# A change to a kernel

A Trainium2 kernel in Tile. Each change is traced through the code before it is run; then its result is given, and at the end why.

## The inputs

From the reference program:

~~~python
kernel_name = 'mk_adaln_ffn_d1_seqx_r2_fff9f0'
~~~

The reference program's inputs, by name, type and shape:

~~~text
x: float32 [4, 1024, 512]
cond_256: float32 [4, 128]
L0_cond_q_right: float32 [4, 128]
L0_cond_spectral_gate: float32 [1, 1, 1, 128]
L0_ffn_gate_w: float32 [8, 512]
L0_ffn_fc1_w: float32 [8, 2048, 512]
L0_ffn_fc1_b: float32 [8, 1, 2048]
L0_ffn_fc2_w: float32 [8, 2048, 512]
L0_ffn_fc2_b: float32 [8, 1, 512]
~~~

## The kernel

This version passes the check below.

~~~python
from contextlib import ExitStack
import concourse.bass as bass
import concourse.tile as tile
from concourse import mybir
from concourse.masks import make_identity, make_upper_triangular
from concourse._compat import with_exitstack
F32 = mybir.dt.float32
BF16 = mybir.dt.bfloat16
I32 = mybir.dt.int32
AF = mybir.ActivationFunctionType
ALU = mybir.AluOpType
AX = mybir.AxisListType
PSUM = bass.MemoryType.PSUM
P = 128
D = 512
NJ = 4
E = 8
K = 2
H = 2048
N = 4096
NT = N // P
CAP = K * (N // E)
NS = E * CAP // P
HALF = 512
HG = 256
NG = H // HG
NHC = H // P
EPS = 1e-8
SIGN_L = ((1, -1, -1, -1), (1, 1, -1, 1), (1, 1, 1, -1), (1, -1, 1, 1))
SIGN_R = ((1, 1, 1, 1), (-1, 1, -1, 1), (-1, 1, 1, -1), (-1, -1, 1, 1))
@with_exitstack
def kernel_body(
    ctx: ExitStack,
    tc: tile.TileContext,
    x: bass.AP,
    xt: bass.AP,
    quat: bass.AP,
    gw: bass.AP,
    b1: bass.AP,
    w1: bass.AP,
    w2: bass.AP,
    b2: bass.AP,
    out: bass.AP,
):
    nc = tc.nc
    V = nc.vector
    const = ctx.enter_context(tc.tile_pool(name="const", bufs=1))
    wpool = ctx.enter_context(tc.tile_pool(name="wpool", bufs=10))
    dram = ctx.enter_context(tc.tile_pool(name="dram", bufs=1, space=bass.MemoryType.DRAM))
    choice = dram.tile([N, 4], F32, name="choice")
    q_sb = const.tile([P, 9], F32, name="q_sb")
    gw_sb = const.tile([P, NJ, E], F32, name="gw_sb")
    b1_sb = const.tile([P, E, NHC], F32, name="b1_sb")
    nc.scalar.dma_start(q_sb, quat)
    nc.scalar.dma_start(gw_sb, gw)
    nc.scalar.dma_start(b1_sb, b1)
    ident = const.tile([P, P], F32, name="ident")
    make_identity(nc, ident)
    M = const.tile([P, NJ, NJ], F32, name="M")
    slot_tok = const.tile([P, NS], I32, name="slot_tok")
    slot_add = const.tile([P, NS], I32, name="slot_add")
    def load_w1(e):
        tiles = []
        for g in range(NG):
            t = wpool.tile([P, NJ, HG], F32, tag="w1", name=f"w1_{e}_{g}")
            nc.sync.dma_start(t, w1[e, g])
            tiles.append(t)
        return tiles
    def load_w2(e):
        tiles = []
        for g in range(NG):
            t = wpool.tile([P, 2, D], F32, tag="w2", name=f"w2_{e}_{g}")
            nc.sync.dma_start(
                t, w2[e, g * HG : (g + 1) * HG, :].rearrange("(c p) d -> p c d", p=P)
            )
            tiles.append(t)
        return tiles
    with ExitStack() as rctx:
        rp = rctx.enter_context(tc.tile_pool(name="rp", bufs=1))
        xp = rctx.enter_context(tc.tile_pool(name="xp", bufs=3))
        oh = rctx.enter_context(tc.tile_pool(name="oh", bufs=2))
        rps = rctx.enter_context(tc.tile_pool(name="rps", bufs=1, space=PSUM))
        upper = rp.tile([P, P], BF16, name="upper")
        make_upper_triangular(nc, upper, 1.0, diag=False)
        ones = rp.tile([P, P], BF16, name="ones")
        nc.gpsimd.memset(ones, 1.0)
        def iota(shape, pattern, base, mult, name):
            i = rp.tile(shape, I32, name=name + "_i")
            nc.gpsimd.iota(i, pattern=pattern, base=base, channel_multiplier=mult)
            f = rp.tile(shape, F32, name=name)
            V.tensor_copy(f, i)
            return f
        lane = iota([P, P], [[1, P]], 0, 0, "lane")
        part = iota([P, 1], [[1, 1]], 0, 1, "part")
        rev = iota([P, E], [[-1, E]], E, 0, "rev")
        blk0 = iota([P, E], [[CAP // P, E]], 0, 0, "blk0")
        tno = iota([P, K, NT], [[0, K], [1, NT]], 0, 0, "tno")
        place = iota([P, CAP // P], [[P, CAP // P]], 0, 1, "place")
        qs = q_sb[:, 0:8].rearrange("p (s c) -> p s c", s=2)
        sq = rp.tile([P, 2, NJ], F32, name="sq")
        V.tensor_tensor(sq, qs, qs, ALU.mult)
        ss = rp.tile([P, 2], F32, name="ss")
        V.tensor_reduce(ss, sq, AX.X, ALU.add)
        V.tensor_scalar(ss, ss, EPS, None, ALU.add)
        rt = rp.tile([P, 2], F32, name="rt")
        nc.scalar.activation(rt, ss, AF.Sqrt)
        rr = rp.tile([P, 2], F32, name="rr")
        V.reciprocal(rr, rt)
        rt2 = rp.tile([P, 2], F32, name="rt2")
        V.tensor_tensor(rt2, ss, rr, ALU.mult)
        V.tensor_tensor(rt2, rt2, rt, ALU.add)
        V.tensor_scalar(rt2, rt2, 0.5, None, ALU.mult)
        V.reciprocal(rr, rt2)
        qn = rp.tile([P, 2, NJ], F32, name="qn")
        V.tensor_tensor(qn, qs, rr.unsqueeze(2).to_broadcast([P, 2, NJ]), ALU.mult)
        L = rp.tile([P, NJ, NJ], F32, name="L")
        R = rp.tile([P, NJ, NJ], F32, name="R")
        for i in range(NJ):
            for k in range(NJ):
                c = i ^ k
                V.tensor_scalar(
                    L[:, i, k : k + 1], qn[:, 0, c : c + 1], float(SIGN_L[i][k]), None, ALU.mult
                )
                V.tensor_scalar(
                    R[:, i, k : k + 1],
                    qn[:, 1, c : c + 1],
                    q_sb[:, 8:9],
                    float(SIGN_R[i][k]),
                    ALU.mult,
                    ALU.mult,
                )
        for k in range(NJ):
            left = L[:, :, k : k + 1].to_broadcast([P, NJ, NJ])
            right = R[:, k : k + 1, :].to_broadcast([P, NJ, NJ])
            if k == 0:
                V.tensor_tensor(M, left, right, ALU.mult)
            else:
                t = rp.tile([P, NJ, NJ], F32, tag="mt", name=f"mt{k}")
                V.tensor_tensor(t, left, right, ALU.mult)
                V.tensor_tensor(M, M, t, ALU.add)
        G = rp.tile([P, NJ, E], F32, name="G")
        for i in range(NJ):
            left = M[:, i, :].unsqueeze(2).to_broadcast([P, NJ, E])
            right = gw_sb[:, i : i + 1, :].to_broadcast([P, NJ, E])
            if i == 0:
                V.tensor_tensor(G, left, right, ALU.mult)
            else:
                t = rp.tile([P, NJ, E], F32, tag="gt", name=f"gt{i}")
                V.tensor_tensor(t, left, right, ALU.mult)
                V.tensor_tensor(G, G, t, ALU.add)
        lg_ps = rps.tile([P, NT, E], F32, name="lg_ps")
        per = 512 // P
        for b in range(N // 512):
            xb = xp.tile([P, NJ, 512], F32, tag="xb", name=f"xb{b}")
            nc.sync.dma_start(xb, xt[b])
            for tt in range(per):
                for j in range(NJ):
                    nc.tensor.matmul(
                        lg_ps[:, b * per + tt, :],
                        lhsT=xb[:, j, tt * P : (tt + 1) * P],
                        rhs=G[:, j, :],
                        start=(j == 0),
                        stop=(j == NJ - 1),
                    )
        w1_t = load_w1(0)
        w2_t = load_w2(0)
        nc.sync.dma_start(out, x)
        TE = [P, NT, E]
        def over_e(a):
            return a.unsqueeze(2).to_broadcast(TE)
        mx = rp.tile([P, NT], F32, name="mx")
        V.tensor_reduce(mx, lg_ps, AX.X, ALU.max)
        sc = rp.tile(TE, F32, name="sc")
        V.tensor_tensor(sc, lg_ps, over_e(mx), ALU.subtract)
        nc.scalar.activation(sc, sc, AF.Exp)
        sm = rp.tile([P, NT], F32, name="sm")
        V.tensor_reduce(sm, sc, AX.X, ALU.add)
        V.reciprocal(sm, sm)
        V.tensor_tensor(sc, sc, over_e(sm), ALU.mult)
        mask = rp.tile([P, K, NT, E], BF16, name="mask")
        picked = rp.tile([P, NT, 4], F32, name="picked")
        top = rp.tile([P, K, NT], F32, name="top")
        revb = rev.unsqueeze(1).to_broadcast(TE)
        for j in range(K):
            V.tensor_reduce(top[:, j, :], sc, AX.X, ALU.max)
            eq = rp.tile(TE, F32, tag="eq", name=f"eq{j}")
            V.tensor_tensor(eq, sc, over_e(top[:, j, :]), ALU.is_equal)
            V.tensor_tensor(eq, eq, revb, ALU.mult)
            first = rp.tile([P, NT], F32, tag="first", name=f"first{j}")
            V.tensor_reduce(first, eq, AX.X, ALU.max)
            V.tensor_tensor(mask[:, j], revb, over_e(first), ALU.is_equal)
            nc.gpsimd.tensor_copy(picked[:, :, 2 + j], first)
            if j == 0:
                V.scalar_tensor_tensor(
                    sc.rearrange("p t e -> p (t e)"),
                    mask[:, j].rearrange("p t e -> p (t e)"),
                    -2.0,
                    sc.rearrange("p t e -> p (t e)"),
                    ALU.mult,
                    ALU.add,
                )
        den = rp.tile([P, NT], F32, name="den")
        V.tensor_tensor(den, top[:, 0, :], top[:, 1, :], ALU.add)
        V.reciprocal(den, den)
        for j in range(K):
            nc.gpsimd.tensor_tensor(picked[:, :, j], top[:, j, :], den, ALU.mult)
        nc.gpsimd.dma_start(choice.rearrange("(t p) c -> p t c", p=P), picked)
        KT = K * NT
        mask_f = mask.rearrange("p k t e -> p (k t e)")
        pre_ps = rps.tile([P, KT, E], F32, name="pre_ps")
        tot_ps = rps.tile([P, KT, E], F32, name="tot_ps")
        nc.tensor.matmul(
            tot_ps.rearrange("p n e -> p (n e)"), lhsT=ones, rhs=mask_f, start=True, stop=True
        )
        nc.tensor.matmul(
            pre_ps.rearrange("p n e -> p (n e)"), lhsT=upper, rhs=mask_f, start=True, stop=True
        )
        cum = rp.tile([P, KT, E], F32, tag="cum", bufs=2, name="cum0")
        V.memset(cum[:, 0:1, :], 0.0)
        V.tensor_copy(cum[:, 1:, :], tot_ps[:, : KT - 1, :])
        s = 1
        while s < KT:
            nxt = rp.tile([P, KT, E], F32, tag="cum", bufs=2, name=f"cum{s}")
            V.tensor_copy(nxt[:, :s, :], cum[:, :s, :])
            V.tensor_tensor(nxt[:, s:, :], cum[:, s:, :], cum[:, : KT - s, :], ALU.add)
            cum = nxt
            s *= 2
        count = rp.tile([P, E], F32, name="count")
        V.tensor_tensor(count, cum[:, KT - 1, :], tot_ps[:, KT - 1, :], ALU.add)
        rank = rp.tile([P, KT, E], F32, name="rank")
        V.tensor_tensor(rank, cum, pre_ps, ALU.add)
        mask_n = mask.rearrange("p k t e -> p (k t) e")
        V.tensor_tensor(rank, rank, mask_n, ALU.mult)
        loc = rp.tile([P, KT], F32, name="loc")
        V.tensor_reduce(loc, rank, AX.X, ALU.add)
        V.tensor_tensor(
            rank, mask_n, blk0.unsqueeze(1).to_broadcast([P, KT, E]), ALU.mult
        )
        hi = rp.tile([P, KT], F32, name="hi")
        V.tensor_reduce(hi, rank, AX.X, ALU.add)
        valid = rp.tile([P, KT], F32, name="valid")
        V.tensor_scalar(valid, loc, float(CAP), None, ALU.is_lt)
        loc_i = rp.tile([P, KT], I32, name="loc_i")
        V.tensor_copy(loc_i, loc)
        V.tensor_scalar(loc_i, loc_i, P - 1, None, ALU.bitwise_and)
        lo = rp.tile([P, KT], F32, name="lo")
        V.tensor_copy(lo, loc_i)
        up = rp.tile([P, KT], F32, name="up")
        V.tensor_tensor(up, loc, lo, ALU.subtract)
        V.scalar_tensor_tensor(hi, up, 1.0 / P, hi, ALU.mult, ALU.add)
        V.tensor_scalar(up, valid, -1000.0, 1000.0, ALU.mult, ALU.add)
        V.tensor_tensor(hi, hi, up, ALU.add)
        tok_ps = rps.tile([P, 2, NS], F32, name="tok_ps")
        CH = 16
        tno_f = tno.rearrange("p k t -> p (k t)")
        for c in range(KT // CH):
            cs = slice(c * CH, (c + 1) * CH)
            A = oh.tile([P, CH, P], BF16, tag="A", name=f"A{c}")
            V.tensor_tensor(
                A,
                lane.unsqueeze(1).to_broadcast([P, CH, P]),
                lo[:, cs].unsqueeze(2).to_broadcast([P, CH, P]),
                ALU.is_equal,
            )
            B = oh.tile([P, CH, NS], BF16, tag="B", name=f"B{c}")
            V.tensor_tensor(
                B,
                lane[:, :NS].unsqueeze(1).to_broadcast([P, CH, NS]),
                hi[:, cs].unsqueeze(2).to_broadcast([P, CH, NS]),
                ALU.is_equal,
            )
            W = oh.tile([P, CH, 2, NS], BF16, tag="W", name=f"W{c}")
            V.tensor_scalar(W[:, :, 0, :], B, part, None, ALU.mult)
            V.tensor_tensor(
                W[:, :, 1, :],
                B,
                tno_f[:, cs].unsqueeze(2).to_broadcast([P, CH, NS]),
                ALU.mult,
            )
            for i in range(CH):
                n = c * CH + i
                nc.tensor.matmul(
                    tok_ps.rearrange("p a s -> p (a s)"),
                    lhsT=A[:, i, :],
                    rhs=W[:, i].rearrange("p a s -> p (a s)"),
                    start=(n == 0),
                    stop=(n == KT - 1),
                )
        tok = rp.tile([P, 2, NS], F32, name="tok")
        V.tensor_copy(tok, tok_ps)
        tokf = rp.tile([P, NS], F32, name="tokf")
        V.scalar_tensor_tensor(tokf, tok[:, 1, :], float(P), tok[:, 0, :], ALU.mult, ALU.add)
        V.tensor_scalar(tokf, tokf, float(N - 1), None, ALU.min)
        V.tensor_copy(slot_tok, tokf)
        SE = [P, E, CAP // P]
        empty = rp.tile(SE, F32, name="empty")
        V.tensor_tensor(
            empty,
            place.unsqueeze(1).to_broadcast(SE),
            count.unsqueeze(2).to_broadcast(SE),
            ALU.is_ge,
        )
        use = rp.tile([P, NS], F32, name="use")
        V.scalar_tensor_tensor(
            use, empty.rearrange("p e s -> p (e s)"), float(N), tokf, ALU.mult, ALU.add
        )
        V.tensor_copy(slot_add, use)
    hp = ctx.enter_context(tc.tile_pool(name="hp", bufs=18))
    xdp = ctx.enter_context(tc.tile_pool(name="xdp", bufs=2))
    xgp = ctx.enter_context(tc.tile_pool(name="xgp", bufs=8))
    op = ctx.enter_context(tc.tile_pool(name="op", bufs=3))
    sp = ctx.enter_context(tc.tile_pool(name="sp", bufs=3))
    ps_x = ctx.enter_context(tc.tile_pool(name="ps_x", bufs=1, space=PSUM))
    ps_h = ctx.enter_context(tc.tile_pool(name="ps_h", bufs=2, space=PSUM))
    ps_o = ctx.enter_context(tc.tile_pool(name="ps_o", bufs=2, space=PSUM))
    NH = E * CAP // HALF
    PER = HALF // P
    def gather(n, src, tag):
        tiles = []
        for st in range(PER):
            t = xgp.tile([P, D], F32, tag=tag, name=f"{tag}_{n}_{st}")
            s = n * PER + st
            nc.gpsimd.indirect_dma_start(
                out=t,
                out_offset=None,
                in_=src,
                in_offset=bass.IndirectOffsetOnAxis(ap=slot_tok[:, s : s + 1], axis=0),
            )
            tiles.append(t)
        return tiles
    def weights(n):
        e = n // (CAP // HALF)
        c = sp.tile([P, PER, 4], F32, tag="c", name=f"c_{n}")
        for st in range(PER):
            s = n * PER + st
            nc.gpsimd.indirect_dma_start(
                out=c[:, st, :],
                out_offset=None,
                in_=choice,
                in_offset=bass.IndirectOffsetOnAxis(ap=slot_tok[:, s : s + 1], axis=0),
            )
        mine = sp.tile([P, PER, K], F32, tag="mine", name=f"mine_{n}")
        V.tensor_scalar(mine, c[:, :, K:], float(E - e), None, ALU.is_equal)
        V.tensor_tensor(mine, mine, c[:, :, :K], ALU.mult)
        w = sp.tile([P, PER], F32, tag="w", name=f"w_{n}")
        V.tensor_reduce(w, mine, AX.X, ALU.add)
        return w
    def rotate(n, xg):
        xps = []
        for j in range(NJ):
            t = ps_x.tile([P, HALF], F32, tag=f"xps{j}", name=f"xps_{n}_{j}")
            for st in range(PER):
                nc.tensor.transpose(
                    t[:, st * P : (st + 1) * P], xg[st][:, j * P : (j + 1) * P], ident
                )
            xps.append(t)
        xd = xdp.tile([P, NJ, HALF], F32, tag="xd", name=f"xd_{n}")
        for i in range(NJ):
            nc.scalar.activation(xd[:, i, :], xps[0], AF.Copy, scale=M[:, i, 0:1])
        for j in range(1, NJ):
            for i in range(NJ):
                V.scalar_tensor_tensor(
                    xd[:, i, :], xps[j], M[:, i, j : j + 1], xd[:, i, :], ALU.mult, ALU.add
                )
        return xd
    xg_cur = gather(0, x, "xg")
    xg_next = gather(1, x, "xg")
    xd = rotate(0, xg_cur)
    b2_sb = None
    for n in range(NH):
        e, half = divmod(n, CAP // HALF)
        if half == 0:
            b2_sb = op.tile([P, D], F32, tag="b2", bufs=2, name=f"b2_{e}")
            nc.gpsimd.dma_start(b2_sb, b2[e : e + 1, :].to_broadcast([P, D]))
        last = half == CAP // HALF - 1
        hT = []
        for hc in range(NHC):
            ph = ps_h.tile([P, HALF], F32, tag="ph", name=f"ph_{n}_{hc}")
            g, o = divmod(hc * P, HG)
            for c in range(NJ):
                nc.tensor.matmul(
                    ph,
                    lhsT=w1_t[g][:, c, o : o + P],
                    rhs=xd[:, c, :],
                    start=(c == 0),
                    stop=(c == NJ - 1),
                )
            h = hp.tile([P, HALF], F32, tag="h", name=f"h_{n}_{hc}")
            nc.scalar.activation(h, ph, AF.Relu, bias=b1_sb[:, e, hc : hc + 1])
            hT.append(h)
        if last and e + 1 < E:
            w1_t = load_w1(e + 1)
        if n + 1 < NH:
            xg_cur, xg_next = xg_next, (gather(n + 2, x, "xg") if n + 2 < NH else None)
            xd = rotate(n + 1, xg_cur)
        wgt = weights(n)
        xo = gather(n, out, "xo")
        for st in range(PER):
            po = ps_o.tile([P, D], F32, tag="po", name=f"po_{n}_{st}")
            for hc in range(NHC):
                nc.tensor.matmul(
                    po,
                    lhsT=hT[hc][:, st * P : (st + 1) * P],
                    rhs=w2_t[hc // 2][:, hc % 2, :],
                    start=(hc == 0),
                    stop=(hc == NHC - 1),
                )
            o_sb = op.tile([P, D], F32, tag="o", name=f"o_{n}_{st}")
            V.tensor_tensor(o_sb, po, b2_sb, ALU.add)
            V.scalar_tensor_tensor(o_sb, o_sb, wgt[:, st : st + 1], xo[st], ALU.mult, ALU.add)
            s = n * PER + st
            nc.gpsimd.indirect_dma_start(
                out=out,
                out_offset=bass.IndirectOffsetOnAxis(ap=slot_add[:, s : s + 1], axis=0),
                in_=o_sb,
                in_offset=None,
                bounds_check=N - 1,
                oob_is_err=False,
            )
        if last and e + 1 < E:
            w2_t = load_w2(e + 1)
def kernel(**inputs):
    import numpy as np
    import concourse.bacc as bacc
    from concourse.bass_utils import run_bass_kernel_spmd
    a = {k: np.asarray(v) for k, v in inputs.items()}
    x = np.ascontiguousarray(a["x"]).reshape(N, D)
    quat = np.concatenate(
        [
            a["cond_256"].T,
            a["L0_cond_q_right"].T,
            a["L0_cond_spectral_gate"].reshape(1, P).T,
        ],
        axis=1,
    )
    laid = {
        "x": x,
        "xt": x.reshape(N // 512, 512, NJ, P).transpose(0, 3, 2, 1),
        "quat": quat,
        "gw": a["L0_ffn_gate_w"].reshape(E, NJ, P).transpose(2, 1, 0),
        "b1": a["L0_ffn_fc1_b"].reshape(E, NHC, P).transpose(2, 0, 1),
        "w1": a["L0_ffn_fc1_w"].reshape(E, NG, HG, NJ, P).transpose(0, 1, 4, 3, 2),
        "w2": a["L0_ffn_fc2_w"],
        "b2": a["L0_ffn_fc2_b"].reshape(E, D),
    }
    nc = bacc.Bacc("TRN2", target_bir_lowering=False, num_devices=1)
    arrays, args = {}, []
    for name, v in laid.items():
        v = np.ascontiguousarray(v)
        arrays[f"in_{name}_dram"] = v
        args.append(
            nc.dram_tensor(
                f"in_{name}_dram", v.shape, mybir.dt.from_np(v.dtype), kind="ExternalInput"
            ).ap()
        )
    args.append(nc.dram_tensor("out_0_dram", (N, D), F32, kind="ExternalOutput").ap())
    with tile.TileContext(nc) as tc:
        kernel_body(tc, *args)
    r = run_bass_kernel_spmd(nc, [arrays], core_ids=[0])
    return r.results[0]["out_0_dram"].reshape(4, 1024, D)
~~~

## The check

Each version is built for the chip and then run in the instruction-level simulator with its race detector on. The run must end, and the outputs must be finite and agree with the reference within bounds. A version can fail by a data race, a semaphore race, a deadlock, NaN or inf, wrong values, a read of memory that it has not written, or a refusal by the build. The simulator fills memory that was never written with NaN and refuses most reads of bytes that still belong to an earlier tile. Tile gives a tile its slot at its first write; tiles of one tag take their slots in the order in which the code first writes them, while other ready work may be reordered; a deadlock over slots is found when the kernel is built. The race detector takes semaphore waits and drains, with what follows from them, as order. Queue order serves between TensorE's matmuls and transposes, except in the row-tile case below; on another engine it does not order a compute instruction's write after an earlier compute instruction's read, whatever the distance. It also counts as data races, when nothing orders them, two engines on one PSUM bank and 32-partition quadrant, reads included; two matmuls from different row tiles of one tiling mode into one bank and quadrant; and two Pool instructions in which different Q7 cores both read or both write the same 16 partitions, the cores being counted from each operand's start partition. A wait on an engine's compute instruction covers its earlier compute instructions. Most reads of SBUF or PSUM bytes last written under another tensor's name are refused, padding included.

## Change 1, to the kernel above

~~~diff
--- before.py
+++ after.py
@@ -22,9 +22,12 @@
 CAP = K * (N // E)
 NS = E * CAP // P
 HALF = 512
-HG = 256
-NG = H // HG
+PER = HALF // P
+NG = 4
+HG = H // NG
+HB = HG // 2
 NHC = H // P
+DB = D // 2
 EPS = 1e-8
 SIGN_L = ((1, -1, -1, -1), (1, 1, -1, 1), (1, 1, 1, -1), (1, -1, 1, 1))
 SIGN_R = ((1, 1, 1, 1), (-1, 1, -1, 1), (-1, 1, 1, -1), (-1, -1, 1, 1))
@@ -45,7 +48,8 @@
     nc = tc.nc
     V = nc.vector
     const = ctx.enter_context(tc.tile_pool(name="const", bufs=1))
-    wpool = ctx.enter_context(tc.tile_pool(name="wpool", bufs=10))
+    wpool = ctx.enter_context(tc.tile_pool(name="wpool", bufs=2))
+    wsum = ctx.enter_context(tc.tile_pool(name="wsum", bufs=1))
     dram = ctx.enter_context(tc.tile_pool(name="dram", bufs=1, space=bass.MemoryType.DRAM))
     choice = dram.tile([N, 4], F32, name="choice")
     q_sb = const.tile([P, 9], F32, name="q_sb")
@@ -59,22 +63,50 @@
     M = const.tile([P, NJ, NJ], F32, name="M")
     slot_tok = const.tile([P, NS], I32, name="slot_tok")
     slot_add = const.tile([P, NS], I32, name="slot_add")
-    def load_w1(e):
-        tiles = []
-        for g in range(NG):
-            t = wpool.tile([P, NJ, HG], F32, tag="w1", name=f"w1_{e}_{g}")
-            nc.sync.dma_start(t, w1[e, g])
-            tiles.append(t)
-        return tiles
-    def load_w2(e):
-        tiles = []
-        for g in range(NG):
-            t = wpool.tile([P, 2, D], F32, tag="w2", name=f"w2_{e}_{g}")
-            nc.sync.dma_start(
-                t, w2[e, g * HG : (g + 1) * HG, :].rearrange("(c p) d -> p c d", p=P)
-            )
-            tiles.append(t)
-        return tiles
+    def load_w1(k):
+        e, g = divmod(k, NG)
+        w = wpool.tile([P, 2, 2, 2, HB], F32, tag="w1", name=f"w1_{k}")
+        nc.sync.dma_start(w, w1[e, g])
+        return w
+    def load_w2(k):
+        e, g = divmod(k, NG)
+        w = wpool.tile([P, 2, 2, D], F32, tag="w2", name=f"w2_{k}")
+        nc.sync.dma_start(
+            w, w2[e, g * HG : (g + 1) * HG, :].rearrange("(a c p) d -> p a c d", p=P, c=2)
+        )
+        return w
+    def sums(pool, tag, k, shape, b11, b12, b21, b22, minus=False):
+        t = [pool.tile(shape, F32, tag=f"{tag}{i}", name=f"{tag}{i}_{k}") for i in range(4)]
+        G = nc.gpsimd
+        steps = [
+            lambda: G.tensor_tensor(t[0], b12, b11, ALU.subtract),
+            lambda: G.tensor_tensor(t[1], b22, t[0], ALU.subtract),
+            lambda: G.tensor_tensor(t[2], *((b12, b22) if minus else (b22, b12)), ALU.subtract),
+            lambda: G.tensor_tensor(t[3], b21, t[1], ALU.subtract),
+        ]
+        return [b11, b21, b22, t[3], t[0], t[1], t[2]], steps
+    def left1(k, w):
+        s = [wsum.tile([P, 2, HB], F32, tag=f"s{i}", name=f"s{i}_{k}") for i in range(4)]
+        G = nc.gpsimd
+        steps = [
+            lambda: G.tensor_tensor(s[0], w[:, 1, 0], w[:, 1, 1], ALU.add),
+            lambda: G.tensor_tensor(s[1], s[0], w[:, 0, 0], ALU.subtract),
+            lambda: G.tensor_tensor(s[2], w[:, 0, 0], w[:, 1, 0], ALU.subtract),
+            lambda: G.tensor_tensor(s[3], w[:, 0, 1], s[1], ALU.subtract),
+        ]
+        return [w[:, 0, 0], w[:, 0, 1], s[3], w[:, 1, 1], s[0], s[1], s[2]], steps
+    def right2(k, w):
+        return sums(
+            wsum,
+            "t",
+            k,
+            [P, 2, DB],
+            w[:, 0, :, :DB],
+            w[:, 0, :, DB:],
+            w[:, 1, :, :DB],
+            w[:, 1, :, DB:],
+            minus=True,
+        )
     with ExitStack() as rctx:
         rp = rctx.enter_context(tc.tile_pool(name="rp", bufs=1))
         xp = rctx.enter_context(tc.tile_pool(name="xp", bufs=3))
@@ -162,8 +194,11 @@
                         start=(j == 0),
                         stop=(j == NJ - 1),
                     )
-        w1_t = load_w1(0)
-        w2_t = load_w2(0)
+        w1_next, w2_next = load_w1(0), load_w2(0)
+        left_next, steps = left1(0, w1_next)
+        right_next, more = right2(0, w2_next)
+        for f in [*steps, *more]:
+            f()
         nc.sync.dma_start(out, x)
         TE = [P, NT, E]
         def over_e(a):
@@ -305,120 +340,324 @@
             use, empty.rearrange("p e s -> p (e s)"), float(N), tokf, ALU.mult, ALU.add
         )
         V.tensor_copy(slot_add, use)
-    hp = ctx.enter_context(tc.tile_pool(name="hp", bufs=18))
+    hp = ctx.enter_context(tc.tile_pool(name="hp", bufs=2))
+    up = ctx.enter_context(tc.tile_pool(name="up", bufs=2))
+    rp2 = ctx.enter_context(tc.tile_pool(name="rp2", bufs=1))
+    vp = ctx.enter_context(tc.tile_pool(name="vp", bufs=3))
     xdp = ctx.enter_context(tc.tile_pool(name="xdp", bufs=2))
-    xgp = ctx.enter_context(tc.tile_pool(name="xgp", bufs=8))
-    op = ctx.enter_context(tc.tile_pool(name="op", bufs=3))
-    sp = ctx.enter_context(tc.tile_pool(name="sp", bufs=3))
+    xtp = ctx.enter_context(tc.tile_pool(name="xtp", bufs=1))
+    xgp = ctx.enter_context(tc.tile_pool(name="xgp", bufs=4))
+    op = ctx.enter_context(tc.tile_pool(name="op", bufs=2))
+    ap = ctx.enter_context(tc.tile_pool(name="ap", bufs=1))
+    sp = ctx.enter_context(tc.tile_pool(name="sp", bufs=2))
     ps_x = ctx.enter_context(tc.tile_pool(name="ps_x", bufs=1, space=PSUM))
-    ps_h = ctx.enter_context(tc.tile_pool(name="ps_h", bufs=2, space=PSUM))
-    ps_o = ctx.enter_context(tc.tile_pool(name="ps_o", bufs=2, space=PSUM))
-    NH = E * CAP // HALF
-    PER = HALF // P
-    def gather(n, src, tag):
-        tiles = []
-        for st in range(PER):
-            t = xgp.tile([P, D], F32, tag=tag, name=f"{tag}_{n}_{st}")
-            s = n * PER + st
+    ps_1 = ctx.enter_context(tc.tile_pool(name="ps_1", bufs=2, space=PSUM))
+    ps_2 = ctx.enter_context(tc.tile_pool(name="ps_2", bufs=3, space=PSUM))
+    SLOTS = CAP // P
+    NK = E * NG
+    LAG = 2
+    def gather(e, tiles, src, tag):
+        out_tiles = []
+        for st in tiles:
+            t = xgp.tile([P, D], F32, tag=tag, name=f"{tag}_{e}_{st}")
+            s = e * SLOTS + st
             nc.gpsimd.indirect_dma_start(
                 out=t,
                 out_offset=None,
                 in_=src,
                 in_offset=bass.IndirectOffsetOnAxis(ap=slot_tok[:, s : s + 1], axis=0),
             )
-            tiles.append(t)
-        return tiles
-    def weights(n):
-        e = n // (CAP // HALF)
-        c = sp.tile([P, PER, 4], F32, tag="c", name=f"c_{n}")
-        for st in range(PER):
-            s = n * PER + st
+            out_tiles.append(t)
+        return out_tiles
+    def weights(e):
+        c = sp.tile([P, SLOTS, 4], F32, tag="c", name=f"c_{e}")
+        for st in range(SLOTS):
+            s = e * SLOTS + st
             nc.gpsimd.indirect_dma_start(
                 out=c[:, st, :],
                 out_offset=None,
                 in_=choice,
                 in_offset=bass.IndirectOffsetOnAxis(ap=slot_tok[:, s : s + 1], axis=0),
             )
-        mine = sp.tile([P, PER, K], F32, tag="mine", name=f"mine_{n}")
+        mine = sp.tile([P, SLOTS, K], F32, tag="mine", name=f"mine_{e}")
         V.tensor_scalar(mine, c[:, :, K:], float(E - e), None, ALU.is_equal)
         V.tensor_tensor(mine, mine, c[:, :, :K], ALU.mult)
-        w = sp.tile([P, PER], F32, tag="w", name=f"w_{n}")
+        w = sp.tile([P, SLOTS], F32, tag="w", name=f"w_{e}")
         V.tensor_reduce(w, mine, AX.X, ALU.add)
         return w
-    def rotate(n, xg):
-        xps = []
-        for j in range(NJ):
-            t = ps_x.tile([P, HALF], F32, tag=f"xps{j}", name=f"xps_{n}_{j}")
+    class Slots:
+        def __init__(self, e):
+            self.e = e
+            self.a = xdp.tile([P, NJ, HALF], F32, tag="xa", name=f"xa_{e}")
+            self.c = xtp.tile([P, 2, HALF], F32, tag="xc", name=f"xc_{e}")
+            self.b = xdp.tile([P, 2, HALF], F32, tag="xb", name=f"xb_{e}")
+            self.xg = {}
+        def gather(self, half):
+            self.xg[half] = gather(
+                self.e, range(half * PER, (half + 1) * PER), x, "xg"
+            )
+        def of(self, half, i):
+            return self.a[:, i] if half == 0 else (self.c[:, i] if i < 2 else self.b[:, i - 2])
+        def transposed(self, half, j, pool, tag):
+            t = pool.tile([P, HALF], F32, tag=tag, name=f"xps_{self.e}_{half}_{j}")
             for st in range(PER):
                 nc.tensor.transpose(
-                    t[:, st * P : (st + 1) * P], xg[st][:, j * P : (j + 1) * P], ident
+                    t[:, st * P : (st + 1) * P],
+                    self.xg[half][st][:, j * P : (j + 1) * P],
+                    ident,
                 )
-            xps.append(t)
-        xd = xdp.tile([P, NJ, HALF], F32, tag="xd", name=f"xd_{n}")
-        for i in range(NJ):
-            nc.scalar.activation(xd[:, i, :], xps[0], AF.Copy, scale=M[:, i, 0:1])
-        for j in range(1, NJ):
+            return t
+        def add(self, half, i, j, t):
+            to = self.of(half, i)
+            if j == 0:
+                nc.scalar.activation(to, t, AF.Copy, scale=M[:, i, 0:1])
+            else:
+                V.scalar_tensor_tensor(to, t, M[:, i, j : j + 1], to, ALU.mult, ALU.add)
+        def factors(self):
+            return sums(
+                xtp,
+                "x",
+                self.e,
+                [P, 2, HALF],
+                self.a[:, :2],
+                self.c,
+                self.a[:, 2:],
+                self.b,
+            )
+    background = []
+    def turn():
+        if background:
+            background.pop(0)()
+    def product1(out, m, factors, n, first):
+        for c in range(2):
+            nc.tensor.matmul(
+                out[:, m],
+                lhsT=factors[0][n][:, c, m * P : (m + 1) * P],
+                rhs=factors[1][n][:, c, :],
+                start=first and c == 0,
+                stop=c == 1,
+                skip_group_check=True,
+            )
+    def product2(out, st0, factors, n, first):
+        for m in range(2):
+            for c in range(2):
+                nc.tensor.matmul(
+                    out[:, m],
+                    lhsT=factors[0][n][:, c, (st0 + m) * P : (st0 + m + 1) * P],
+                    rhs=factors[1][n][:, c, :],
+                    start=first and m == 0 and c == 0,
+                    stop=c == 1,
+                    skip_group_check=True,
+                )
+    hidden = {}
+    def layer1(k, factors):
+        e, g = divmod(k, NG)
+        lo, hi = (b1_sb[:, e, g * 4 + 2 * a : g * 4 + 2 * a + 2] for a in range(2))
+        a = ps_1.tile([P, 2, HALF], F32, tag="p1", name=f"a1_{k}")
+        b = ps_1.tile([P, 2, HALF], F32, tag="p1", name=f"b1_{k}")
+        def new(pool, tag, name=None):
+            return pool.tile([P, 2, HALF], F32, tag=tag, name=f"{name or tag}_{k}")
+        def biased(to, m, bias, func=AF.Identity):
+            nc.scalar.activation(to[:, m], a[:, m], func, bias=bias[:, m : m + 1])
+        h11, h21, h22 = (new(hp, t) for t in ("h11", "h21", "h22"))
+        s1, s2, s3, s4 = (new(hp, t) for t in ("hs1", "hs2", "hs3", "hs4"))
+        hidden[k] = [h11, h21, s4, h22, s1, s2, s3]
+        u1 = new(up, "u", "u1")
+        for m in range(2):
+            product1(a, m, factors, 0, True)
+            biased(u1, m, lo)
+            yield
+        for m in range(2):
+            product1(b, m, factors, 1, True)
+            if m == 1:
+                V.tensor_tensor(h11, b, u1, ALU.add)
+                nc.scalar.activation(h11, h11, AF.Relu)
+            yield
+        u2 = new(up, "u", "u2")
+        for m in range(2):
+            product1(a, m, factors, 5, False)
+            biased(u2, m, lo)
+            yield
+        for m in range(2):
+            product1(b, m, factors, 4, True)
+            yield
+        u3 = new(up, "u", "u3")
+        for m in range(2):
+            product1(a, m, factors, 6, False)
+            biased(u3, m, hi)
+            if m == 1:
+                V.tensor_tensor(h22, b, u3, ALU.add)
+                nc.scalar.activation(h22, h22, AF.Relu)
+            yield
+        for m in range(2):
+            product1(a, m, factors, 3, False)
+            biased(h21, m, hi, AF.Relu)
+            yield
+        r12 = new(rp2, "r12")
+        for m in range(2):
+            product1(b, m, factors, 2, False)
+            if m == 1:
+                V.tensor_tensor(r12, b, u2, ALU.add)
+                background[:0] = [
+                    lambda: V.scalar_tensor_tensor(s1, r12, 0.0, h22, ALU.max, ALU.add),
+                    lambda: V.tensor_tensor(s2, s1, h11, ALU.subtract),
+                    lambda: V.scalar_tensor_tensor(s3, r12, 0.0, h11, ALU.max, ALU.subtract),
+                    lambda: V.tensor_tensor(s4, h21, s2, ALU.subtract),
+                ]
+            yield
+    def first_layers():
+        xs = Slots(0)
+        xs.gather(0)
+        for j in range(NJ):
+            t = xs.transposed(0, j, ps_2, "p2")
             for i in range(NJ):
-                V.scalar_tensor_tensor(
-                    xd[:, i, :], xps[j], M[:, i, j : j + 1], xd[:, i, :], ALU.mult, ALU.add
-                )
-        return xd
-    xg_cur = gather(0, x, "xg")
-    xg_next = gather(1, x, "xg")
-    xd = rotate(0, xg_cur)
-    b2_sb = None
-    for n in range(NH):
-        e, half = divmod(n, CAP // HALF)
-        if half == 0:
-            b2_sb = op.tile([P, D], F32, tag="b2", bufs=2, name=f"b2_{e}")
-            nc.gpsimd.dma_start(b2_sb, b2[e : e + 1, :].to_broadcast([P, D]))
-        last = half == CAP // HALF - 1
-        hT = []
-        for hc in range(NHC):
-            ph = ps_h.tile([P, HALF], F32, tag="ph", name=f"ph_{n}_{hc}")
-            g, o = divmod(hc * P, HG)
-            for c in range(NJ):
-                nc.tensor.matmul(
-                    ph,
-                    lhsT=w1_t[g][:, c, o : o + P],
-                    rhs=xd[:, c, :],
-                    start=(c == 0),
-                    stop=(c == NJ - 1),
-                )
-            h = hp.tile([P, HALF], F32, tag="h", name=f"h_{n}_{hc}")
-            nc.scalar.activation(h, ph, AF.Relu, bias=b1_sb[:, e, hc : hc + 1])
-            hT.append(h)
-        if last and e + 1 < E:
-            w1_t = load_w1(e + 1)
-        if n + 1 < NH:
-            xg_cur, xg_next = xg_next, (gather(n + 2, x, "xg") if n + 2 < NH else None)
-            xd = rotate(n + 1, xg_cur)
-        wgt = weights(n)
-        xo = gather(n, out, "xo")
-        for st in range(PER):
-            po = ps_o.tile([P, D], F32, tag="po", name=f"po_{n}_{st}")
-            for hc in range(NHC):
-                nc.tensor.matmul(
-                    po,
-                    lhsT=hT[hc][:, st * P : (st + 1) * P],
-                    rhs=w2_t[hc // 2][:, hc % 2, :],
-                    start=(hc == 0),
-                    stop=(hc == NHC - 1),
-                )
-            o_sb = op.tile([P, D], F32, tag="o", name=f"o_{n}_{st}")
-            V.tensor_tensor(o_sb, po, b2_sb, ALU.add)
-            V.scalar_tensor_tensor(o_sb, o_sb, wgt[:, st : st + 1], xo[st], ALU.mult, ALU.add)
-            s = n * PER + st
-            nc.gpsimd.indirect_dma_start(
-                out=out,
-                out_offset=bass.IndirectOffsetOnAxis(ap=slot_add[:, s : s + 1], axis=0),
-                in_=o_sb,
-                in_offset=None,
-                bounds_check=N - 1,
-                oob_is_err=False,
-            )
-        if last and e + 1 < E:
-            w2_t = load_w2(e + 1)
+                xs.add(0, i, j, t)
+        xs.gather(1)
+        xf, fill = xs.factors()
+        left_f, w1_t, w2_t = left_next, None, None
+        nxt = None
+        for k in range(NK):
+            e, g = divmod(k, NG)
+            if k + 1 < NK:
+                w1_t, w2_t = load_w1(k + 1), load_w2(k + 1)
+                left_n, steps = left1(k + 1, w1_t)
+                loaded[k + 1] = w2_t
+            else:
+                left_n, steps = None, []
+            if g == 0 and e + 1 < E:
+                nxt = Slots(e + 1)
+            if g == NG - 1 and e + 1 < E:
+                xf_n, fill_n = nxt.factors()
+                steps = [f for pair in zip(steps, fill_n) for f in pair]
+                per = 2
+            else:
+                per = 1
+            for i, _ in enumerate(layer1(k, (left_f, xf))):
+                if k == 0 and i in (0, 1, 2, 3):
+                    t = xs.transposed(1, i, ps_2, "p2")
+                    for c in range(NJ):
+                        xs.add(1, c, i, t)
+                    if i == 3:
+                        for f in fill:
+                            f()
+                if e + 1 < E and g < 2 and k > 0 or k == 0 and i > 5:
+                    half = g
+                    if i == (6 if k == 0 else 0):
+                        nxt.gather(half)
+                    if i in (6, 8, 10, 12):
+                        j = (i - 6) // 2
+                        while background:
+                            turn()
+                        t = nxt.transposed(half, j, ps_x, "xps")
+                        if j == 0:
+                            for c in range(NJ):
+                                nxt.add(half, c, j, t)
+                        else:
+                            background.extend(
+                                lambda n=nxt, c=c, j=j, t=t, half=half: n.add(half, c, j, t)
+                                for c in range(NJ)
+                            )
+                if i in (7, 8, 9, 13):
+                    for f in steps[:per]:
+                        f()
+                    steps = steps[per:]
+                yield
+            left_f = left_n
+            if g == NG - 1 and e + 1 < E:
+                xf = xf_n
+    loaded = {}
+    rights = {0: right_next}
+    def second_layers():
+        state = {}
+        def start(k, st0):
+            e, g = divmod(k, NG)
+            if g == 0 and st0 == 0:
+                state["acc"] = ap.tile([P, SLOTS, D], F32, tag="acc", name=f"acc_{e}")
+                b2_sb = op.tile([P, D], F32, tag="b2", bufs=1, name=f"b2_{e}")
+                nc.gpsimd.dma_start(b2_sb, b2[e : e + 1, :].to_broadcast([P, D]))
+                state["before"] = b2_sb.unsqueeze(1).to_broadcast([P, SLOTS, D])
+            if g == 1 and st0 == 0:
+                state["before"] = state["acc"]
+            a = ps_2.tile([P, 2, DB], F32, tag="p2", name=f"a2_{k}_{st0}")
+            v1 = vp.tile([P, 2, DB], F32, tag="v", name=f"v1_{k}_{st0}")
+            product2(a, st0, (hidden[k], rights[k]), 0, True)
+            V.tensor_tensor(v1, a, state["before"][:, st0 : st0 + 2, :DB], ALU.add)
+            return a, v1
+        units = [(k, st0) for k in range(NK) for st0 in range(0, PER, 2)]
+        a, v1 = start(0, 0)
+        yield
+        for n, (k, st0) in enumerate(units):
+            e, g = divmod(k, NG)
+            acc, before = state["acc"], state["before"]
+            factors = (hidden[k], rights[k])
+            top, low = slice(st0, st0 + 2), slice(PER + st0, PER + st0 + 2)
+            o11, o12 = acc[:, top, :DB], acc[:, top, DB:]
+            o21, o22 = acc[:, low, :DB], acc[:, low, DB:]
+            i12, i21, i22 = before[:, top, DB:], before[:, low, :DB], before[:, low, DB:]
+            b = ps_2.tile([P, 2, DB], F32, tag="p2", name=f"b2_{k}_{st0}")
+            product2(b, st0, factors, 1, True)
+            V.tensor_tensor(o11, b, v1, ALU.add)
+            yield
+            v2 = vp.tile([P, 2, DB], F32, tag="v", name=f"v2_{k}_{st0}")
+            product2(a, st0, factors, 5, False)
+            V.tensor_tensor(v2, a, i12, ALU.add)
+            yield
+            product2(b, st0, factors, 4, True)
+            yield
+            v3 = vp.tile([P, 2, DB], F32, tag="v", name=f"v3_{k}_{st0}")
+            product2(a, st0, factors, 6, False)
+            V.tensor_tensor(v3, a, i22, ALU.add)
+            V.tensor_tensor(o22, b, v3, ALU.add)
+            yield
+            last_of_group = st0 + 2 == PER
+            if last_of_group and k + 1 < NK:
+                rights[k + 1], more = right2(k + 1, loaded[k + 1])
+                for f in more[:3]:
+                    f()
+            if n + 1 < len(units):
+                ahead = start(*units[n + 1])
+                yield
+            product2(a, st0, factors, 3, False)
+            V.tensor_tensor(o21, a, i21, ALU.add)
+            yield
+            product2(b, st0, factors, 2, False)
+            V.tensor_tensor(o12, b, v2, ALU.add)
+            if last_of_group and k + 1 < NK:
+                more[3]()
+            if g == NG - 1:
+                if st0 == 0:
+                    state["w"] = weights(e)
+                tiles = (st0, st0 + 1, PER + st0, PER + st0 + 1)
+                rows = gather(e, tiles, out, "xo")
+                for st, xo in zip(tiles, rows):
+                    s = e * SLOTS + st
+                    o_sb = op.tile([P, D], F32, tag="o", name=f"o_{e}_{st}")
+                    V.scalar_tensor_tensor(
+                        o_sb, acc[:, st, :], state["w"][:, st : st + 1], xo, ALU.mult, ALU.add
+                    )
+                    nc.gpsimd.indirect_dma_start(
+                        out=out,
+                        out_offset=bass.IndirectOffsetOnAxis(ap=slot_add[:, s : s + 1], axis=0),
+                        in_=o_sb,
+                        in_offset=None,
+                        bounds_check=N - 1,
+                        oob_is_err=False,
+                    )
+            yield
+            if n + 1 < len(units):
+                a, v1 = ahead
+    with tc.manual_schedule():
+        first, second = first_layers(), second_layers()
+        for _ in range(14 + LAG):
+            next(first)
+            turn()
+        going = True
+        while going:
+            going = False
+            for gen in (first, second):
+                if next(gen, "end") != "end":
+                    going = True
+                turn()
 def kernel(**inputs):
     import numpy as np
     import concourse.bacc as bacc
@@ -439,7 +678,7 @@
         "quat": quat,
         "gw": a["L0_ffn_gate_w"].reshape(E, NJ, P).transpose(2, 1, 0),
         "b1": a["L0_ffn_fc1_b"].reshape(E, NHC, P).transpose(2, 0, 1),
-        "w1": a["L0_ffn_fc1_w"].reshape(E, NG, HG, NJ, P).transpose(0, 1, 4, 3, 2),
+        "w1": a["L0_ffn_fc1_w"].reshape(E, NG, 2, HB, 2, 2, P).transpose(0, 1, 6, 2, 4, 5, 3),
         "w2": a["L0_ffn_fc2_w"],
         "b2": a["L0_ffn_fc2_b"].reshape(E, D),
     }
~~~

### Trace

1. Hunks in order.
   - Constants: `PER`, `NG=4`, `HG=512`, `HB=256`, `DB=256`.
   - Pools: `wpool` goes to bufs=2, `wsum` (bufs=1) is new.
   - Loaders: `load_w1`/`load_w2` now load one group k, 8 KiB per tile. `sums`, `left1` and `right2` build tags `s0..3` and `t0..3`.
   - Router: calls for group 0 are added.
   - Pools after the router: `hp`, `up`, `rp2`, `vp`, `xdp`, `xtp`, `xgp`, `op`, `ap`, `sp`; PSUM `ps_x` 1, `ps_1` 2, `ps_2` 3.
   - Main loop: replaced by generators `first_layers` and `second_layers` under `tc.manual_schedule()`.
   - Host: `w1` gets a new layout.

2. Layout. `reshape(E, NG, 2, HB, 2, 2, P).transpose(0,1,6,2,4,5,3)` gives [E,NG,P,a,b,c,HB], so `w[:, a, b]` is block A(a,b) of shape [P,2,256]. A hidden row is g*512+a*256+m*128+p. The bias slice `g * 4 + 2 * a` has the same chunks, and so does w2's `(a c p)`. They agree.

3. Algebra of layer 1. Left factors are A11, A12, S4, A22, S1, S2, S3 with S1=A21+A22, S2=S1-A11, S3=A11-A21, S4=A12-S2. Right factors are B11, B21, B22, T4=B21-T2, T1, T2, T3.
   - h11 = M0+M1.
   - `a` grows as M0+M5 (u2), then +M6 (u3), then +M3 (h21).
   - `b` restarts with M4: h22 = M4+u3. Then +M2, and r12 = M4+M2+u2.

   All four match Winograd's form. The sign of T4 is reversed, and M3 is accordingly added rather than subtracted.

4. Layer 2. The left matrix is the transposed hidden state: A12=h21, A21=relu(r12). `s3` is relu(r12)-h11, which is -S3. Does that break M6? `minus=True` makes t[2]=b12-b22, the negated T3, so the product is right. `s1` takes max with 0.0 before its add, so the missing Relu on r12 is supplied.

5. PSUM bits. In `product1` each m is its own 2 KiB bank (512 fp32), started at c==0. In `product2` both m share one bank and only m=0,c=0 starts. Would m=1 add to stale data? The Trainium skill's PSUM page says `first_mm` clears the whole bank's bits on the written quadrants and a later unflagged matmul overwrites where they are clear. So m=1,c=0 overwrites and c=1 adds. Product 5 on `a` adds to product 0, as wanted. A restart on `b` (n=4) follows the Vector read of `b` in the code, and Tile orders that pair.

6. Banks: `xps` 1, `p1` 2×2, `p2` 3, in all 8. The router's four are released first. ACT reads bank m of `a` while PE moves to bank 1-m; the next write to bank m waits for that read by Tile's tracking.

7. SBUF bytes after the router, in KiB: wpool 32, wsum 16, hp 7×4×2=56, up 8, rp2 4, vp 6, xdp 16+8=24, xtp 4+16=20, xgp 8+8=16, op 4+2=6, ap 16, in all 204 = 208896 B. const: 64+128+512+512+64+256+256=1792. sp: (128+64+32)×2=448. The sum is 211136 against about 208 KiB; about 1,700 B are left. It fits, closely. In the router phase 32+16 plus xp 24, oh 20 and small tiles stays far below.

8. Generator counts. `layer1` yields 14 times. First's next number m is k=(m-1)//14, i=(m-1)%14. Second has finished m-17 nexts when first's m begins. Second's group k occupies nexts 14k+2..14k+15, after the initial one.

9. `hp`, 2 slots. h11 of k+2 is written at first next 14k+32, when second has finished 14k+15, exactly the last product of group k. No reader of the old tile remains behind it. The other six tags are written later still.

10. `s*`, `t*`, `x*` have 1 slot. New s0/x0 are written in the body of i=7, after product 4 (i=6,7); s1/x1 at i=8, after product 5 (i=4,5); s2/x2 at i=9, after product 6 (i=8,9); s3/x3 at i=13, after products 3 and 2. For right factors, `more[:3]` follows product 6 and `more[3]` follows products 3 and 2. On expert 0, `fill` runs at i==3, before product 5 at i=4.

11. `v`, 3 slots: v1,v2,v3, then the next v1 after the old v1 is dead; v2 dies at o12. `p2`: a, b and the ahead `a` make three. `u`: u3 takes u1's slot. `r12` is read by s1 and s3 through `background`, drained within two rounds of the main loop. `xps`, 1 slot: `while background: turn()` empties its readers before the next transpose. `acc`, 1 slot: `start` only names the new one; its first write is o11 of the next unit, after the old o_sb reads through the local `acc`.

12. s4 at k=0: queued at next 14, turns after 14,15,16,17 issue s1,s2,s3,s4. Second starts afterwards, so every hidden factor is written before its matmul.

13. `w2`, 2 slots. `load_w2(k + 1)` is at first next 14k+1. The slot's holder w2_{k-1} is last read at second next 14k+1, which pairs with first next 14k+17. So the load stands earlier in the code than the reads it must wait for; for k=1, w2_2 waits for w2_0, whose second-layer matmuls are not yet issued. Is this a cycle? SP carries only weight loads here. Behind w2_{k+1} waits w1_{k+2}, first used by the Pool step at first next 14k+22. By then PE's and Pool's streams already hold second's next 14k+1. No instruction that frees w2_{k-1} needs w1_{k+2} or w2_{k+1}: right2(k+1) comes at second 14k+13. With order kept per engine, the waits are acyclic for k=1, a middle k, and k=30. If `manual_schedule` meant one total order for allocation, the build would stop. What that context does is not printed, so this stays a risk rather than a finding.

14. `w1`: w1_{k-1}'s last read is i=11 of k-1, before load k+1. `xg`: four tiles per half, all transposed before the next gather (i=12 at k=0, then i==0 at k=1). Apart from the adds that build it, `xc` is read only by `fill`, at g=3 or at i==3.

15. Output. Each unit gathers four tiles from `out` and scatters four; slots in one expert name different tokens, and empty slots go out of bounds and are dropped. Tile tracks `out` between units. The bias enters once, through `before` at g=0; later groups use `acc`. Token tiles `top`/`low` match `Slots` halves 0-3 and 4-7.

16. Operands. Pool touches only SBUF; each Vector op has at most one PSUM input; outputs are fp32. Every Pool operand starts at partition 0. `gather` inside class `Slots` resolves to the outer function, and `loaded` is bound before the generators run.

17. Weighing. Algebra, bits, banks and slots agree. The riskiest access is the early w2 load into a slot with later readers, closed by SP holding only weight loads and by the first use of w1_{k+2} at `if i in (7, 8, 9, 13)`. A build deadlock is the chief alternative, the tight SBUF sum the next. The forecast is a pass.

Verdict before the run: it passes the check (chance of passing: 66 in 100).

### Result

The version passed the check.

## Why change 1 passed

A near version deadlocked:

~~~text
DeadlockException: Deadlock detected!
Tile s3_1_674 (needed by I-820, InstTensorTensor from kernel.py::95) is waiting for a slot of tag 's3' of pool 'wsum' (bufs=1); all of that tag's slots are held by s3_0_347.
Tile xps_1_0_3_811 (needed by I-812, InstMatmult from kernel.py::403) is waiting for a slot of tag 'xps' of pool 'ps_x' (bufs=1); all of that tag's slots are held by xps_1_0_2_798.
Tile w2_2_824 (needed by I-825, InstDMACopy from kernel.py::74) is waiting for a slot of tag 'w2' of pool 'wpool' (bufs=2); all of that tag's slots are held by w2_0_342, w2_1_669.
If the tiles on a line above must be live at the same time, raise bufs= for their tag or give some of them another tag.
[cut]
~~~

From that version to this one:

~~~diff
--- before.py
+++ after.py
@@ -76,5 +76,5 @@
         )
         return w
-    def sums(pool, tag, k, shape, b11, b12, b21, b22):
+    def sums(pool, tag, k, shape, b11, b12, b21, b22, minus=False):
         t = [pool.tile(shape, F32, tag=f"{tag}{i}", name=f"{tag}{i}_{k}") for i in range(4)]
         G = nc.gpsimd
@@ -82,5 +82,5 @@
             lambda: G.tensor_tensor(t[0], b12, b11, ALU.subtract),
             lambda: G.tensor_tensor(t[1], b22, t[0], ALU.subtract),
-            lambda: G.tensor_tensor(t[2], b22, b12, ALU.subtract),
+            lambda: G.tensor_tensor(t[2], *((b12, b22) if minus else (b22, b12)), ALU.subtract),
             lambda: G.tensor_tensor(t[3], b21, t[1], ALU.subtract),
         ]
@@ -106,4 +106,5 @@
             w[:, 1, :, :DB],
             w[:, 1, :, DB:],
+            minus=True,
         )
     with ExitStack() as rctx:
@@ -546,4 +547,6 @@
                     if i in (6, 8, 10, 12):
                         j = (i - 6) // 2
+                        while background:
+                            turn()
                         t = nxt.transposed(half, j, ps_x, "xps")
                         if j == 0:
~~~

The narrowest place is the single `xps` slot during k=0. There the prologue gives only one `turn()` per `next(first)`.

Without the `while background:` drain, the four j=1 adds are queued at i=8 and two are issued before i=10. The four j=2 adds then join. At i=12 all four j=2 adds are still unissued when the j=3 transpose is written, and one goes out at the turn after i=12.

At i=13 `V.tensor_tensor(r12, b, u2, ALU.add)` is issued ahead of the other three. It needs the last product on `b`, which stands behind the j=3 transpose on TensorE. That transpose waits for `xps_1_0_2`, whose last three readers stand behind `r12` on Vector. This is a cycle, and it matches the message line for `xps_1_0_3_811`, "held by xps_1_0_2_798". Likely `s3_1` and `w2_2` merely wait downstream: the readers of `s3_0` and `w2_0` come later on TensorE.

`while background: turn()` puts every reader of the old `xps` tile on its queue before the next transpose, so nothing behind `r12` holds the slot that the j=3 transpose needs. In the main loop two turns per round drain four adds between transposes anyway.

The rule comes from the message and the code: a slot must not wait for readers queued behind work that needs the waiting instruction. The `minus` edits fix a sign; the near version's values were not run.

On a chip. No chip run of this version is shown, and a pass in the simulator leaves that open.

The trace in hindsight. The forecast was right. Step 11 holds the deciding line, "`while background: turn()` empties its readers before the next transpose", but it never runs the turns at k=0 or finds the cycle through `r12`. Step 17 calls the w2 load the riskiest access; the near message lists `w2_2` as waiting, yet the lines that cure the deadlock concern `xps`.

Step 15 is false in "Each unit gathers four tiles": only units under `if g == NG - 1` do, 16 of 64.

The recounts of SBUF (211136 B, about 1,700 B left), PSUM banks (8) and generator offsets hold. Step 13 left `manual_schedule` open because its body is not printed; the pass settles that the early w2 load builds, and that the SBUF total fits.

To carry over. When deferred reads of a one-slot tile are queued by hand, count the turns before the tag's next first write, in the prologue as well as the steady loop, and check that no remaining reader is issued behind an instruction that needs work queued after that write.
